# A change to a kernel

A Trainium2 kernel in raw Bass. Each change is traced through the code before it is run; then its result is given, and at the end why.

## The inputs

From the reference program:

~~~python
kernel_name = 'mk_adaln_attn_ffn_d1_seqx_r4_e64c4a'
~~~

The reference program's inputs, by name, type and shape:

~~~text
x: float32 [4, 512, 512]
fside_BxSxS_0: float32 [4, 512, 512]
cond_512: float32 [4, 128]
L0_cond_w: float32 [512]
L0_cond_u: float32 [512]
L0_attn_W_in: float32 [512, 512]
L0_attn_b_in: float32 [512]
L0_attn_W_decay: float32 [512, 512]
L0_attn_b_decay: float32 [512]
L0_attn_W_gate: float32 [512, 512]
L0_attn_b_gate: float32 [512]
L0_attn_W_out: float32 [512, 512]
L0_attn_b_out: float32 [512]
L0_attn_decay_bias: float32 [512]
L0_cond2_w: float32 [512]
L0_cond2_u: float32 [512]
L0_ffn_Wg: float32 [512, 8]
L0_ffn_w1: float32 [8, 512, 2048]
L0_ffn_w2: float32 [8, 2048, 512]
~~~

## The kernel

This version passes the check below. Parts that the changes do not touch are left out, as marked.

~~~python
from contextlib import ExitStack
import math
import concourse.bass as bass
from concourse import mybir
F32 = mybir.dt.float32
F32R = mybir.dt.float32r
BF16 = mybir.dt.bfloat16
I32 = mybir.dt.int32
U32 = mybir.dt.uint32
ALU = mybir.AluOpType
ACT = mybir.ActivationFunctionType
AX = mybir.AxisListType
P = 128
B, T, C = 4, 512, 512
CT = C // P
TT = T // P
NE, DFF, TOPK = 8, 2048, 2
CAP = math.ceil(1.25 * B * T * TOPK / NE)
ST = CAP // P
ROW = C + NE + 1
NO_TOKEN = 1 << 20
CAPV, DEN_MIN = 30.0, 1e-8
FT = DFF // P
FC = 4
NC = FT // FC
PIECES = 2 * FC
W1C, W2C, U1C, U2C, BIN, BGATE, BOUT, BDEC, DBIAS = range(9)
GATE_TILES = [(0, e) for e in range(CT)] + [(m, e) for e in range(CT) for m in (1, 2)]
IN_PSUM = 2
Z_COPIES = len(GATE_TILES) - IN_PSUM
def first_batch(b):
    return isinstance(b, int) and b == 0
def at_least(b, n):
    return not isinstance(b, int) or b >= n
class Steps:
    def __init__(self, eng, sem, base):
        self.eng, self.sem, self.base, self.n = eng, sem, base, 0
    def mark(self, ins):
        ins.then_inc(self.sem, 1)
        self.n += 1
    def wait(self):
        self.eng.wait_ge(self.sem, self.base + self.n)
    def do(self, ins):
        self.mark(ins)
        self.wait()
def build_program(nc, x, fside, cond, w1c, u1c, W_in, b_in, W_decay, b_decay, W_gate, b_gate,
                  W_out, b_out, decay_bias, w2c, u2c, Wg, w1, w2, out):
    slots = nc.dram_tensor("slots", ((NE + 1) * CAP, ROW), F32, kind="Internal").ap()
    out_rows = out.rearrange("b t c -> (b t) c")
    with ExitStack() as ctx:
        def sb(name, shape, dt=F32):
            return ctx.enter_context(nc.sbuf_tensor(name, shape, dt))
        ident = sb("ident", [P, P])
        counts = sb("counts", [P, NE], I32)
        with ExitStack() as phase:
            conditioning_and_routing(nc, phase, ident, counts, slots, out_rows, x, fside, cond, w1c, u1c,
                                     W_in, b_in, W_decay, b_decay, W_gate, b_gate, W_out, b_out,
                                     decay_bias, w2c, u2c, Wg)
        with ExitStack() as phase:
            experts(nc, phase, ident, counts, slots, out_rows, w1, w2)
def conditioning_and_routing(nc, ctx, ident, counts, slots, out_rows, x, fside, cond, w1c, u1c,
                             W_in, b_in, W_decay, b_decay, W_gate, b_gate, W_out, b_out,
                             decay_bias, w2c, u2c, Wg):
    def sb(name, shape, dt=F32):
        return ctx.enter_context(nc.sbuf_tensor(name, shape, dt))
    def ps(name, shape, dt=F32):
        return ctx.enter_context(nc.psum_tensor(name, shape, dt))
    def sem(name):
        return ctx.enter_context(nc.semaphore(name))
# ... lines 70 to 74 left out
    vec = sb("vec", [P, 9, CT])
    wm = sb("wm", [P, 4, CT, C])
    wg = sb("wg", [P, CT, NE])
    tf = sb("tf", [P, B])
# ... lines 79 to 102 left out
    x2_rows = sb("x2_rows", [P, TT, C])
    r2_rows = sb("r2_rows", [P, TT, ROW])
    logit = sb("logit", [P, TT, NE])
    top = sb("top", [P, TT, NE])
# ... lines 107 to 117 left out
    dest = sb("dest", [P, 2, TT], U32)
    ps_f = ps("ps_f", [P, T])
    ps_x = ps("ps_x", [P, T])
    ps_mm = ps("ps_mm", [P, 3, T])
    bank = lambda e: ps_x[:] if e == 1 else ps_mm[:, (0, None, 1, 2)[e], :]
    ps_to = ps("ps_to", [P, C])
    ps_small = ps("ps_small", [P, 512])
    ps_logit = ps_small[:, 0:32].rearrange("p (i e) -> p i e", i=TT)
    ps_pos = ps_small[:, 32:64].rearrange("p (i e) -> p i e", i=TT)
    ps_count = ps_small[:, 64:72]
    ps_decay = ps("ps_decay", [P, 512])[:, 0:B * 2 * CT]
    s_vec, s_w, s_f_in, s_x_in = sem("vec_in"), sem("w_in"), sem("f_in"), sem("x_in")
    s_init, s_x2_out, s_disp = sem("slots_init"), sem("x2_out"), sem("dispatched")
    s_pool_setup, s_template, s_consts = sem("pool_setup"), sem("template"), sem("consts_ready")
    s_setup_v, s_setup_a = sem("setup_dve"), sem("setup_act")
    s_f_tp, s_x_tp, s_k, s_xT = sem("f_transposed"), sem("x_transposed"), sem("k_ready"), sem("xT_ready")
    s_caps, s_ek, s_euk, s_ekv, s_eukv = sem("caps_ready"), sem("ek_ready"), sem("euk_ready"), sem("ekv_ready"), sem("eukv_ready")
    s_bwd, s_scaled, s_den, s_ln, s_rec, s_newton, s_ratio = (
        sem("bwd_done"), sem("scaled_ready"), sem("den_ready"), sem("ln_ready"), sem("recip_ready"),
        sem("newton_ready"), sem("ratio_ready"))
    s_fold, s_vt = sem("fold_steps"), sem("vectors_transposed")
    s_sig1, s_r1, s_mm, s_z, s_gates = sem("sig1_ready"), sem("r1_ready"), sem("mm_done"), sem("z_ready"), sem("gates_ready")
    s_rec_steps, s_y, s_wo, s_x2, s_sig2, s_r2 = (
        sem("recurrence_steps"), sem("y_ready"), sem("wout_done"), sem("x2_ready"), sem("sig2_ready"), sem("r2_ready"))
    s_to, s_ev_x2, s_ev_r2, s_logit = sem("rows_transposed"), sem("x2_rows_ready"), sem("r2_rows_ready"), sem("logits_done")
    s_route, s_shift, s_pexp, s_sel, s_pos, s_dest, s_count = (
        sem("route_steps"), sem("shift_ready"), sem("prob_exp"), sem("sel_ready"), sem("pos_done"), sem("dest_ready"), sem("count_done"))
    N_V = 9
    N_VEC = N_V + 1
    ROUTE_STEPS = 17 + 2 * TT
    vec_cond = z_gate[:, 0, :]
    vec_rows = z_gate[0:N_V * CT, 1, 0:P]
    block = ctx.enter_context(nc.Block())
    def col(b, c, ct):
        return bass.ds(b * (2 * CT) + (c * CT + ct), 1)
    @block.sync
    def _(sp):
        def load_f(b):
            sp.dma_start(f_rows[:], fside[bass.ds(b, 1)].rearrange("o (i p) c -> p (o i) c", p=P)).then_inc(s_f_in, 16)
        def load_x(b):
            sp.dma_start(x_rows[:], x[bass.ds(b, 1)].rearrange("o (i p) c -> p (o i) c", p=P)).then_inc(s_x_in, 16)
        def store(b):
            sp.wait_ge(s_ev_x2, TT * (b + 1))
            sp.dma_start(out_rows[bass.ds(b * T, T)].rearrange("(i p) c -> p i c", p=P), x2_rows[:]).then_inc(s_x2_out, 16)
        load_f(0)
        load_x(0)
        sp.dma_start(vec_cond[:], cond.rearrange("b d -> (b d)").partition_broadcast(P)).then_inc(s_vec, 16)
        for n, v in ((W1C, w1c), (W2C, w2c), (U1C, u1c), (U2C, u2c), (BIN, b_in), (BGATE, b_gate),
                     (BOUT, b_out), (BDEC, b_decay), (DBIAS, decay_bias)):
            sp.dma_start(vec_rows[n * CT:(n + 1) * CT, :], v.rearrange("(t p) -> t p", p=P)).then_inc(s_vec, 16)
        for n, w in enumerate((W_in, W_decay, W_gate, W_out)):
            sp.dma_start(wm[:, n], w.rearrange("(t p) n -> p t n", p=P)).then_inc(s_w, 16)
        sp.dma_start(wg[:], Wg.rearrange("(t p) e -> p t e", p=P)).then_inc(s_w, 16)
        sp.wait_ge(s_template, 2)
        for n in range((NE + 1) * ST):
            sp.dma_start(slots[n * P:(n + 1) * P, :], r2_rows[:, 0, :]).then_inc(s_init, 16)
        with sp.Fori(1, B) as b:
            sp.wait_ge(s_f_tp, b * CT)
            load_f(b)
            sp.wait_ge(s_x_tp, b * CT)
            load_x(b)
        store(0)
        sp.wait_ge(s_f_tp, B * CT)
        load_f(B - 1)
        with sp.Fori(1, B) as b:
            store(b)
        sp.wait_ge(s_f_in, 16 * (B + 1))
        sp.wait_ge(s_x2_out, 16 * B)
        sp.wait_ge(s_init, 16 * (NE + 1) * ST)
    @block.gpsimd
    def _(pool):
        g = nc.gpsimd
        setup = Steps(pool, s_pool_setup, 0)
        setup.mark(g.memset(ident[:], 0.0))
        setup.mark(g.memset(lower[:], 1.0))
        setup.do(g.memset(ones[:], 1.0))
        setup.mark(g.affine_select(out=ident[:], in_=ident[:], compare_op=ALU.not_equal, fill=1.0, base=0,
                                   pattern=[[-1, P]], channel_multiplier=1))
        setup.mark(g.affine_select(out=lower[:], in_=lower[:], compare_op=ALU.is_gt, fill=0.0, base=0,
                                   pattern=[[1, P]], channel_multiplier=-1))
        setup.mark(g.iota(expert_no[:], [[0, TT], [1, NE]], base=0, channel_multiplier=0,
                          allow_small_or_imprecise_dtypes=True))
        setup.mark(g.iota(slot_base[:], [[0, TT], [CAP, NE]], base=0, channel_multiplier=0,
                          allow_small_or_imprecise_dtypes=True))
        setup.mark(g.iota(token_no[:], [[P, B * TT]], base=0, channel_multiplier=1))
        g.memset(carry[:], 0.0).then_inc(s_consts, 1)
        def products(u, ct):
            r = ct % 2
            pool.wait_ge(s_ek, u + 1)
            if not isinstance(u, int) or u >= 2:
                pool.wait_ge(s_den, u - 1)
            g.tensor_tensor(ekv[:, r], ek[:, r], kT[:, r], ALU.mult).then_inc(s_ekv, 1)
            pool.wait_ge(s_euk, u + 1)
            g.tensor_tensor(eukv[:, r, 0], euk[:, r, 0], kT[:, r], ALU.mult)
            g.tensor_tensor(eukv[:, r, 1], euk[:, r, 1], kT[:, r], ALU.mult).then_inc(s_eukv, 1)
        def newton(u, ct):
            r = ct % 2
            for c in range(2):
                pool.wait_ge(s_rec, 2 * u + c + 1)
                g.tensor_tensor(sums[:, r, c, 1], sums[:, r, c, 1], recip0[:, c], ALU.mult)
                g.tensor_tensor(sums[:, r, c, 0], sums[:, r, c, 0], recip0[:, c], ALU.mult).then_inc(s_newton, 1)
        def conditioning(b):
            for s in range(CT + 1):
                if s >= 1:
                    newton(b * CT + (s - 1), s - 1)
                if s < CT:
                    products(b * CT + (s + 1), (s + 1) % CT)
        def dispatch(b):
            pool.wait_ge(s_ev_r2, TT * (b + 1))
            pool.wait_ge(s_dest, b + 1)
            if first_batch(b):
                pool.wait_ge(s_init, 16 * (NE + 1) * ST)
            pool.nop(nofuse=True)
            for i in range(TT):
                for k in range(TOPK):
                    pool.indirect_dma_start(
                        out=slots, out_offset=bass.IndirectOffsetOnAxis(ap=dest[:, k, i:i + 1], axis=0),
                        in_=r2_rows[:, i, :], in_offset=None, bounds_check=NE * CAP - 1, oob_is_err=False,
                    ).then_inc(s_disp, 16)
        products(0, 0)
        conditioning(0)
        conditioning(1)
        with pool.Fori(2, B) as b:
            conditioning(b)
            dispatch(b - 2)
        dispatch(B - 2)
        dispatch(B - 1)
        pool.wait_ge(s_disp, 16 * TT * TOPK * B)
    @block.tensor
    def _(pe):
        def transpose_f(b, ct):
            u = b * CT + ct
            if ct == 0:
                pe.wait_ge(s_f_in, 16 * (b + 1))
            if not (isinstance(u, int) and u == 0):
                pe.wait_ge(s_k, u)
            for i in range(TT):
                last = nc.tensor.transpose(ps_f[:, i * P:(i + 1) * P], f_rows[:, i, ct * P:(ct + 1) * P], ident[:])
            last.then_inc(s_f_tp, 1)
        def transpose_x(b, ct):
            if ct == 0:
                pe.wait_ge(s_x_in, 16 * (b + 1))
                if at_least(b, 2):
                    pe.wait_ge(s_x2, CT * (b - 1))
            if not (first_batch(b) and ct == 0):
                pe.wait_ge(s_xT, b * CT + ct)
            for i in range(TT):
                last = nc.tensor.transpose(ps_x[:, i * P:(i + 1) * P], x_rows[:, i, ct * P:(ct + 1) * P], ident[:])
            last.then_inc(s_x_tp, 1)
        def gate(b, k):
            m, e = GATE_TILES[k]
            if k == 0:
                pe.wait_ge(s_r1, b + 1)
            if k < 3 and at_least(b, 1):
                pe.wait_ge(s_x2, CT * (b - 1) + (1, 3, 4)[k])
            if k >= 3:
                pe.wait_ge(s_z, Z_COPIES * b + k - 2)
            for dt in range(CT):
                last = nc.tensor.matmul(ps_mm[:, k % 3, :], wm[:, m, dt, e * P:(e + 1) * P],
                                        r1T[:, bass.ds(b % 2, 1), dt, :].rearrange("p o t -> p (o t)"),
                                        start=(dt == 0), stop=(dt == CT - 1))
            last.then_inc(s_mm, 1)
        def project(b, x_done):
            for dt in range(CT):
                pe.wait_ge(s_y, CT * b + dt + 1)
                for e in range(CT):
                    if dt == 0 and e == 1:
                        pe.wait_ge(s_xT, CT * x_done)
                    if dt == 0 and e == 2:
                        pe.wait_ge(s_gates, CT * (b + 1))
                    last = nc.tensor.matmul(bank(e), wm[:, 3, dt, e * P:(e + 1) * P], z_gate[:, dt, :],
                                            start=(dt == 0), stop=(dt == CT - 1))
                    if dt == CT - 1:
                        last.then_inc(s_wo, 1)
        def x2_row(b, i):
            if i == 0:
                pe.wait_ge(s_x2, CT * (b + 1))
                if at_least(b, 1):
                    pe.wait_ge(s_ev_r2, TT * b)
            else:
                pe.wait_ge(s_ev_x2, TT * b + i)
            for ct in range(CT):
                last = nc.tensor.transpose(ps_to[:, ct * P:(ct + 1) * P], z_dec[:, ct, i * P:(i + 1) * P], ident[:])
            last.then_inc(s_to, 1)
        def r2_row(b, i):
            if i == 0:
                pe.wait_ge(s_r2, b + 1)
                pe.wait_ge(s_ev_x2, TT * (b + 1))
            else:
                pe.wait_ge(s_ev_r2, TT * b + i)
            for ct in range(CT):
                last = nc.tensor.transpose(ps_to[:, ct * P:(ct + 1) * P], sig[:, ct, i * P:(i + 1) * P], ident[:])
            last.then_inc(s_to, 1)
        def logits(b):
            pe.wait_ge(s_r2, b + 1)
            if at_least(b, 1):
                pe.wait_ge(s_dest, b)
            for i in range(TT):
                for ct in range(CT):
                    last = nc.tensor.matmul(ps_logit[:, i, :], sig[:, ct, i * P:(i + 1) * P], wg[:, ct, :],
                                            start=(ct == 0), stop=(ct == CT - 1))
            last.then_inc(s_logit, 1)
        def places(b):
            pe.wait_ge(s_sel, b + 1)
            for i in range(TT):
                nc.tensor.matmul(ps_pos[:, i, :], lower[:], sel[:, i, :], start=True, stop=False)
                for j in range(i):
                    nc.tensor.matmul(ps_pos[:, i, :], ones[:], sel[:, j, :], start=False, stop=False)
                last = nc.tensor.matmul(ps_pos[:, i, :], ones[:], carry[:], start=False, stop=True)
            last.then_inc(s_pos, 1)
        def step(b, cond, gates, tail):
            if cond:
                transpose_f(b, 1)
            if tail:
                project(b - 2, b if cond else B)
            if cond:
                transpose_f(b, 2)
            for k in range(len(GATE_TILES)):
                if gates:
                    gate(b - 1, k)
                if tail and k < TT:
                    x2_row(b - 2, k)
                if tail and k == 5:
                    logits(b - 2)
                if tail and 5 <= k <= 8:
                    r2_row(b - 2, k - 5)
                if cond and k == 2:
                    transpose_f(b, 3)
                if cond and k == 5:
                    transpose_f(b + 1, 0)
                if cond and 6 <= k <= 9:
                    transpose_x(b, k - 6)
                if tail and k == 9:
                    places(b - 2)
        pe.wait_ge(s_pool_setup, 8)
        pe.wait_ge(s_vec, 16 * N_VEC)
        nc.tensor.transpose(ps_small[:, 0:N_V * CT], vec_rows, ident[0:N_V * CT, 0:N_V * CT]).then_inc(s_vt, 1)
        pe.wait_ge(s_consts, 2)
        transpose_f(0, 0)
        step(0, True, False, False)
        pe.wait_ge(s_w, 16 * 5)
        step(1, True, True, False)
        with pe.Fori(2, B) as b:
            step(b, True, True, True)
        step(B, False, True, True)
        step(B + 1, False, False, True)
        pe.wait_ge(s_dest, B)
        nc.tensor.matmul(ps_count, ones[:], carry[:], start=True, stop=True).then_inc(s_count, 1)
    @block.scalar
    def _(act):
        a = nc.scalar
        def copy_f(b, ct):
            u = b * CT + ct
            act.wait_ge(s_f_tp, u + 1)
            if at_least(u, 2):
                act.wait_ge(s_eukv, u - 1)
            a.activation(kT[:, ct % 2], ps_f[:], ACT.Copy).then_inc(s_k, 1)
        def copy_x(b, ct):
            act.wait_ge(s_x_tp, b * CT + ct + 1)
            if ct == 0 and at_least(b, 2):
                act.wait_ge(s_x2, CT * (b - 1))
            act.nop(nofuse=True)
            a.activation(xT[:, bass.ds(b % 2, 1), ct, :], ps_x[:].rearrange("p (o t) -> p o t", o=1),
                         ACT.Copy).then_inc(s_xT, 1)
        def exps(b, ct):
            u, r = b * CT + ct, ct % 2
            act.wait_ge(s_caps, u + 1)
            a.activation(ek[:, r], ek[:, r], ACT.Exp).then_inc(s_ek, 1)
            a.activation(euk[:, r], euk[:, r], ACT.Exp).then_inc(s_euk, 1)
        def scale(b, ct):
            u, r = b * CT + ct, ct % 2
            if at_least(u, 1):
                act.wait_ge(s_den, u)
            for c in range(2):
                act.wait_ge(s_bwd, 2 * u + c + 1)
                a.activation(scaled[:, c, :, 1:T], sums[:, r, c, :, 1:T], ACT.Copy,
                             scale=one_md2[:, col(b, c, ct)]).then_inc(s_scaled, 1)
        def first_reciprocal(b, ct):
            u, r = b * CT + ct, ct % 2
            act.wait_ge(s_den, u + 1)
            if not isinstance(b, int) or u >= 1:
                act.wait_ge(s_newton, 2 * u)
            for c in range(2):
                a.activation(recip0[:, c], sums[:, r, c, 1], ACT.Ln).then_inc(s_ln, 1)
            for c in range(2):
                act.wait_ge(s_ln, 2 * u + c + 1)
                a.activation(recip0[:, c], recip0[:, c], ACT.Exp, scale=-1.0).then_inc(s_rec, 1)
        def gate_source(k):
            m, e = GATE_TILES[k]
            return (z_in, z_dec, z_gate)[m], (vec[:, BIN, e:e + 1], bdec[:, e:e + 1], vec[:, BGATE, e:e + 1])[m], e
        def gate_sum(b, k):
            if k == 0 and at_least(b, 1):
                act.wait_ge(s_wo, CT * b)
            if k == CT and at_least(b, 1):
                act.wait_ge(s_to, 2 * TT * (b - 1) + TT)
            z, bias, e = gate_source(k)
            act.wait_ge(s_mm, 12 * b + k + 1)
            a.activation(z[:, e], ps_mm[:, k % 3, :], ACT.Identity, bias=bias).then_inc(s_z, 1)
        def inputs(b):
            act.wait_ge(s_z, Z_COPIES * b + CT)
            a.activation(z_in[:], z_in[:], ACT.Silu)
        def gate_functions(b):
            act.wait_ge(s_z, Z_COPIES * (b + 1))
            for k in range(CT, len(GATE_TILES)):
                z, bias, e = gate_source(k)
                if k < Z_COPIES:
                    last = a.activation(z[:, e], z[:, e], ACT.Sigmoid)
                else:
                    act.wait_ge(s_mm, 12 * b + k + 1)
                    last = a.activation(z[:, e], ps_mm[:, k % 3, :], ACT.Sigmoid, bias=bias)
                if GATE_TILES[k][0] == 2:
                    last.then_inc(s_gates, 1)
        def sigmoid_x(b):
            act.wait_ge(s_xT, CT * (b + 1))
            if at_least(b, 1):
                act.wait_ge(s_r1, b)
            if at_least(b, 2):
                act.wait_ge(s_to, 2 * TT * (b - 1))
            act.nop(nofuse=True)
            a.activation(sig[:], xT[:, bass.ds(b % 2, 1)].rearrange("p o c t -> p (o c) t"), ACT.Sigmoid).then_inc(s_sig1, 1)
        def sigmoid_x2(b, r1_done):
            act.wait_ge(s_x2, CT * (b + 1))
            act.wait_ge(s_r1, r1_done)
            if at_least(b, 1):
                act.wait_ge(s_to, 2 * TT * b)
            a.activation(sig[:], z_dec[:], ACT.Sigmoid).then_inc(s_sig2, 1)
        def x2_row(b, i):
            if i == 0 and at_least(b, 1):
                act.wait_ge(s_x2_out, 16 * b)
            act.wait_ge(s_to, 2 * TT * b + i + 1)
            a.activation(x2_rows[:, i], ps_to[:], ACT.Copy).then_inc(s_ev_x2, 1)
        def r2_row(b, i):
            if i == 0 and first_batch(b):
                act.wait_ge(s_init, 16 * (NE + 1) * ST)
            elif i == 0:
                act.wait_ge(s_disp, 16 * TT * TOPK * b)
            act.wait_ge(s_to, 2 * TT * b + TT + i + 1)
            a.activation(r2_rows[:, i, 0:C], ps_to[:], ACT.Copy).then_inc(s_ev_r2, 1)
        def probabilities(b):
            act.wait_ge(s_shift, b + 1)
            a.activation(pe_[:], pe_[:], ACT.Exp).then_inc(s_pexp, 1)
        def step(b, cond, gates, tail):
            def sums_of(ks):
                if gates:
                    for k in ks:
                        gate_sum(b - 1, k)
            def unit(s):
                if cond:
                    copy_f(b if s + 1 < CT else b + 1, (s + 1) % CT)
                    if s >= 1:
                        first_reciprocal(b, s - 1)
                    scale(b, s)
                    exps(b if s + 1 < CT else b + 1, (s + 1) % CT)
            if cond:
                act.preload_act_table_set("natural_log_exp_and_others")
            unit(0)
            unit(1)
            if tail:
                sigmoid_x2(b - 2, b if cond else B)
                act.preload_act_table_set("natural_log_exp_and_others")
            for k in (0, 1, 2):
                sums_of([k])
                if tail:
                    x2_row(b - 2, k)
            unit(2)
            for k in (3, 4, 5, 6):
                sums_of([k])
                if tail and k == 3:
                    x2_row(b - 2, k)
                if tail and k >= 5:
                    r2_row(b - 2, k - 5)
            if cond:
                copy_x(b, 0)
            unit(3)
            for k in (7, 8):
                sums_of([k])
                if tail:
                    r2_row(b - 2, k - 5)
                if cond:
                    copy_x(b, k - 6)
            if tail:
                probabilities(b - 2)
            if cond:
                first_reciprocal(b, CT - 1)
            if gates:
                inputs(b - 1)
            sums_of([9])
            if cond:
                copy_x(b, CT - 1)
            if gates:
                gate_functions(b - 1)
            if cond:
                sigmoid_x(b)
        act.wait_ge(s_setup_v, 1)
        setup = Steps(act, s_setup_a, 0)
        setup.do(a.activation(ew[:], vec[:, W1C:W2C + 1, :], ACT.Exp))
        setup.do(a.activation(ew[:], ew[:], ACT.Exp, scale=-1.0))
        act.wait_ge(s_setup_v, 2)
        setup.do(a.activation(tf[:], tf[:], ACT.Sigmoid))
        act.wait_ge(s_consts, 2)
        copy_f(0, 0)
        exps(0, 0)
        step(0, True, False, False)
        step(1, True, True, False)
        with act.Fori(2, B) as b:
            step(b, True, True, True)
        step(B, False, True, True)
        step(B + 1, False, False, True)
    @block.vector
    def _(dve):
        v = nc.vector
        d0 = lambda b, c, ct, n: ps_decay[:, col(b, c, ct)].to_broadcast([P, n])
        setup = Steps(dve, s_setup_v, 0)
        dve.wait_ge(s_vt, 1)
        setup.do(v.tensor_copy(vec[:].rearrange("p n t -> p (n t)"), ps_small[:, 0:N_V * CT]))
        dve.wait_ge(s_vec, 16 * N_VEC)
        setup.mark(v.tensor_reduce(tf[:], vec_cond.rearrange("p (b d) -> p b d", b=B), AX.X, ALU.add))
        setup.mark(v.tensor_tensor(bdec[:], vec[:, BDEC], vec[:, DBIAS], ALU.add))
        dve.wait_ge(s_setup_a, 3)
        setup.mark(v.tensor_scalar(half_tf[:], tf[:], 0.5, 0.5, ALU.mult, ALU.add))
        setup.mark(v.tensor_scalar(neg_scale[:], tf[:], 0.2, 0.8, ALU.mult, ALU.add))
        setup.wait()
        setup.mark(v.tensor_scalar(neg_scale[:], neg_scale[:], -1.0, None, ALU.mult))
        for b in range(B):
            setup.mark(v.tensor_scalar(decay[:, b * 2 * CT:(b + 1) * 2 * CT], ew[:].rearrange("p c t -> p (c t)"),
                                       half_tf[:, b:b + 1], None, ALU.mult))
        setup.wait()
        setup.mark(v.tensor_copy(ps_decay, decay[:]))
        setup.mark(v.tensor_scalar(one_m[:], decay[:], -1.0, 1.0, ALU.mult, ALU.add))
        setup.wait()
        v.scalar_tensor_tensor(out=one_md2[:], in0=decay[:], scalar=1.0, in1=one_m[:], op0=ALU.add,
                               op1=ALU.mult).then_inc(s_consts, 1)
        v.memset(r2_rows[:], 0.0).then_inc(s_template, 1)
        dve.wait_ge(s_template, 1)
        v.memset(r2_rows[:, 0, C + NE:ROW].bitcast(U32), NO_TOKEN).then_inc(s_template, 1)
        def caps(b, ct):
            u, r = b * CT + ct, ct % 2
            dve.wait_ge(s_k, u + 1)
            if at_least(u, 2):
                dve.wait_ge(s_den, u - 1)
            v.tensor_scalar(ek[:, r], kT[:, r], CAPV, None, ALU.min)
            for c in range(2):
                last = v.tensor_scalar(euk[:, r, c], kT[:, r], vec[:, U1C + c, ct:ct + 1], CAPV, ALU.add, ALU.min)
            last.then_inc(s_caps, 1)
        def backward(b, ct):
            u, r = b * CT + ct, ct % 2
            dve.wait_ge(s_ekv, u + 1)
            if at_least(u, 2):
                dve.wait_ge(s_ratio, u - 1)
            for c in range(2):
                v.tensor_tensor_scan(sums[:, r, c, 1, ::-1], d0(b, c, ct, T), ek[:, r, ::-1], 0.0, ALU.mult, ALU.add)
                v.tensor_tensor_scan(sums[:, r, c, 0, ::-1], d0(b, c, ct, T), ekv[:, r, ::-1], 0.0, ALU.mult, ALU.add).then_inc(s_bwd, 1)
# ... lines 570 to 586 left out
        def ratio(b, ct):
            u, r = b * CT + ct, ct % 2
            for c, dst in enumerate((r1T, ratio2)):
                dve.wait_ge(s_newton, 2 * u + c + 1)
                if ct == 0 and at_least(b, 2):
                    dve.wait_ge(*((s_mm, 12 * (b - 1)) if c == 0 else (s_r2, b - 1)))
                last = v.scalar_tensor_tensor(out=dst[:, bass.ds(b % 2, 1), ct, :],
# ... lines 594 to 597 left out
        def first_out(b):
            dve.wait_ge(s_sig1, b + 1)
            dve.wait_ge(s_ratio, CT * (b + 1))
            r1 = r1T[:, bass.ds(b % 2, 1)].rearrange("p o c t -> p (o c) t")
            v.scalar_tensor_tensor(out=r1, in0=r1, scalar=neg_scale[:, bass.ds(b, 1)], in1=sig[:],
                                   op0=ALU.mult, op1=ALU.mult).then_inc(s_r1, 1)
        def recurrence(b):
            steps = Steps(dve, s_rec_steps, 2 * CT * b)
            for e in range(CT):
                dve.wait_ge(s_gates, CT * b + e + 1)
                steps.do(v.scalar_tensor_tensor(out=z_in[:, e], in0=z_dec[:, e], scalar=1.0, in1=z_in[:, e],
                                                op0=ALU.subtract, op1=ALU.mult))
                steps.do(v.tensor_tensor_scan(z_in[:, e], z_dec[:, e], z_in[:, e], 0.0, ALU.mult, ALU.subtract))
                v.tensor_tensor(z_gate[:, e], z_gate[:, e], z_in[:, e], ALU.mult).then_inc(s_y, 1)
        def residual(b):
            for e in range(CT):
                dve.wait_ge(s_wo, CT * b + e + 1)
                if e == 0:
                    dve.wait_ge(s_y, CT * (b + 1))
                v.scalar_tensor_tensor(out=z_dec[:, e:e + 1], in0=bank(e).rearrange("p (o t) -> p o t", o=1), scalar=vec[:, BOUT, e:e + 1],
                                       in1=xT[:, bass.ds(b % 2, 1), e, :], op0=ALU.add, op1=ALU.add).then_inc(s_x2, 1)
        def second_out(b):
            dve.wait_ge(s_sig2, b + 1)
            v.scalar_tensor_tensor(out=sig[:], in0=ratio2[:, bass.ds(b % 2, 1)].rearrange("p o c t -> p (o c) t"),
                                   scalar=neg_scale[:, bass.ds(b, 1)], in1=sig[:],
                                   op0=ALU.mult, op1=ALU.mult).then_inc(s_r2, 1)
        bc = lambda ap: ap.to_broadcast([P, TT, NE])
        def select(b, st):
            dve.wait_ge(s_logit, b + 1)
# ... lines 627 to 635 left out
            st.do(v.tensor_copy(top_f[:], top_i[:]))
            for k in range(TOPK):
                st.mark(v.tensor_tensor(oh[:, k], expert_no[:], bc(top_f[:, :, k:k + 1]), ALU.is_equal))
            st.wait()
# ... lines 640 to 642 left out
        def place(b, st):
            dve.wait_ge(s_ev_r2, TT * (b + 1))
            st.mark(v.tensor_copy(r2_rows[:, :, C + NE:ROW].bitcast(U32),
                                  token_no[:, bass.ds(b * TT, TT)].rearrange("p (i o) -> p i o", o=1)))
            dve.wait_ge(s_pexp, b + 1)
            st.do(v.tensor_reduce(psum_[:], pe_[:], AX.X, ALU.add))
            st.do(v.reciprocal(psum_[:], psum_[:]))
            st.mark(v.tensor_tensor(r2_rows[:, :, C:C + NE], pe_[:], bc(psum_[:].rearrange("p (i o) -> p i o", o=1)), ALU.mult))
            dve.wait_ge(s_pos, b + 1)
            st.do(v.tensor_scalar(slot_t[:], ps_pos, float(CAP), float(NO_TOKEN), ALU.is_ge, ALU.mult))
            st.do(v.tensor_tensor(slot_f[:], ps_pos, slot_t[:], ALU.add))
            st.do(v.tensor_tensor(slot_f[:], slot_f[:], slot_base[:], ALU.add))
            for k in range(TOPK):
                st.do(v.tensor_tensor(slot_t[:], slot_f[:], oh[:, k], ALU.mult))
                st.do(v.tensor_reduce(dest_f[:, k], slot_t[:], AX.X, ALU.add))
            st.do(v.tensor_tensor(carry[:], carry[:], sel_sum[:], ALU.add))
            if not (first_batch(b)):
                dve.wait_ge(s_disp, 16 * TT * TOPK * b)
            v.tensor_copy(dest[:], dest_f[:]).then_inc(s_dest, 1)
            assert st.n == ROUTE_STEPS, st.n
        dve.wait_ge(s_consts, 2)
        dve.wait_ge(s_pool_setup, 8)
        def step(b, cond, gates, tail):
            st = Steps(dve, s_route, ROUTE_STEPS * (b - 2)) if tail else None
            for s in range(CT):
                if cond:
                    backward(b, s)
                    caps(b if s + 1 < CT else b + 1, (s + 1) % CT)
                if tail and s == 0:
                    residual(b - 2)
                if cond:
                    fold(b, s)
                if tail and s == 1:
                    second_out(b - 2)
                if tail and s == 2:
                    select(b - 2, st)
                if cond and s >= 1:
                    ratio(b, s - 1)
            if cond:
                ratio(b, CT - 1)
            if gates:
                recurrence(b - 1)
            if cond:
                first_out(b)
            if tail:
                place(b - 2, st)
        caps(0, 0)
        step(0, True, False, False)
        step(1, True, True, False)
        with dve.Fori(2, B) as b:
            step(b, True, True, True)
        step(B, False, True, True)
# ... lines 695 to 698 left out
def experts(nc, ctx, ident, counts, slots, out_rows, w1, w2):
    def sb(name, shape, dt=F32):
        return ctx.enter_context(nc.sbuf_tensor(name, shape, dt))
    def ps(name, shape, dt=F32):
        return ctx.enter_context(nc.psum_tensor(name, shape, dt))
    def sem(name):
        return ctx.enter_context(nc.semaphore(name))
    FW = FC * P
# ... lines 707 to 709 left out
    w2h, w2l = sb("w2h", [P, 2, FC, C], F32R), sb("w2l", [P, 2, FC, C], F32R)
    rows = sb("rows", [P, ST, ROW])
    xh, xl = sb("xh", [P, 2, CT, CAP], F32R), sb("xl", [P, 2, CT, CAP], F32R)
    hh, hl = sb("hh", [P, 2, CAP], F32R), sb("hl", [P, 2, CAP], F32R)
    y = sb("y", [P, ST, C])
    gate = sb("gate", [P, ST])
    token = sb("token", [P, ST], U32)
    ps_y = ps("ps_y", [P, ST, C])
    ps_h = ps("ps_h", [P, 2, 512])
    ps_t = ps("ps_t", [P, CT, P])
    s_w, s_rows = [sem("weights_in_even"), sem("weights_in_odd")], sem("rows_in")
    s_wh, s_wl = sem("weights_high"), sem("weights_low")
    s_tp, s_xh, s_xl = sem("rows_transposed2"), sem("x_high"), sem("x_low")
    s_h, s_hh, s_hl, s_f = sem("hidden_done"), sem("hidden_high"), sem("hidden_low"), sem("hidden_used")
    s_y, s_ya, s_yv = sem("y_done"), sem("y_even"), sem("y_odd")
    s_gate, s_token, s_add = sem("gate_ready"), sem("token_ready"), sem("rows_added")
    s_y0 = sem("y_cleared")
    SPLIT_AT = {0: range(0, 0), 1: range(0, 3), 2: range(3, 7), 3: range(7, 8)}
    TURN_AT = {3: 0, 5: 1, 7: 2, 9: 3, 11: 4}
    CLASSES = (3, 4, 5)
    def piece(n, high, low, ring):
        if n < CT:
            return high[0][:, ring, n], low[0][:, ring, n], raw1[:, ring, n]
        return high[1][:, ring, n - CT], low[1][:, ring, n - CT], raw2[:, ring, n - CT]
    def by_class(eng, e, body):
        n = eng.value_load(counts[0:1, bass.ds(e, 1)], min_val=0, max_val=B * T)
        with eng.If(n < CLASSES[0] * P + 1):
            body(CLASSES[0])
        with eng.Else():
            with eng.If(n < CLASSES[1] * P + 1):
                body(CLASSES[1])
            with eng.Else():
                body(CLASSES[2])
    block = ctx.enter_context(nc.Block())
    @block.sync
    def _(sp):
        def weights(e, c):
            sp.dma_start(raw1[:, c % 2], w1[bass.ds(e, 1), :, c * FW:(c + 1) * FW].rearrange("o (t p) f -> p (o t) f", p=P)).then_inc(s_w[c % 2], 16)
            sp.dma_start(raw2[:, c % 2], w2[bass.ds(e, 1), c * FW:(c + 1) * FW, :].rearrange("o (t p) n -> p (o t) n", p=P)).then_inc(s_w[c % 2], 16)
        def load_rows(e):
            sp.dma_start(rows[:], slots[bass.ds(e * CAP, CAP)].rearrange("(i p) c -> p i c", p=P)).then_inc(s_rows, 16)
        def expert(e):
            for c in range(NC):
                if not (isinstance(e, int) and c < 2):
                    sp.wait_ge(s_wl, PIECES * (e * NC + (c - 1)))
                weights(e, c)
                if c == 1:
                    sp.wait_ge(s_tp, ST * (e + 1))
                    sp.wait_ge(s_gate, e + 1)
                    sp.wait_ge(s_token, e + 1)
                    load_rows(e + 1)
        load_rows(0)
        expert(0)
        with sp.Fori(1, NE) as e:
            expert(e)
        sp.wait_ge(s_wl, PIECES * (NE * NC - 1))
        weights(0, 0)
        sp.wait_ge(s_w[0], 32 * (NE * NC // 2 + 1))
        sp.wait_ge(s_w[1], 32 * (NE * NC // 2))
        sp.wait_ge(s_rows, 16 * (NE + 1))
    @block.gpsimd
    def _(pool):
        nc.gpsimd.memset(y[:], 0.0).then_inc(s_y0, 1)
        def expert(e, first):
            pool.wait_ge(s_rows, 16 * (e + 1))
            if not first:
                pool.wait_ge(s_add, 16 * ST * e)
            pool.nop(nofuse=True)
            nc.gpsimd.tensor_copy(token[:], rows[:, :, C + NE:ROW].bitcast(U32).rearrange("p i o -> p (i o)")).then_inc(s_token, 1)
            pool.wait_ge(s_token, e + 1)
            pool.wait_ge(s_ya, e + 2)
            pool.wait_ge(s_yv, e + 2)
            pool.wait_ge(s_y0, 1)
            pool.nop(nofuse=True)
            for i in range(ST):
                pool.indirect_dma_start(
                    out=out_rows, out_offset=bass.IndirectOffsetOnAxis(ap=token[:, i:i + 1], axis=0),
                    in_=y[:, i, :], in_offset=None, bounds_check=B * T - 1, oob_is_err=False,
                    compute_op=ALU.add).then_inc(s_add, 16)
        expert(0, True)
        with pool.Fori(1, NE) as e:
            expert(e, False)
        pool.wait_ge(s_add, 16 * ST * NE)
    @block.tensor
    def _(pe):
        def turn(e, i):
            pe.wait_ge(s_rows, 16 * (e + 1))
            if not (isinstance(e, int) and i == 0):
                pe.wait_ge(s_xl, ST * e + i)
            for ct in range(CT):
                last = nc.tensor.transpose(ps_t[:, ct, :], rows[:, i, ct * P:(ct + 1) * P], ident[:])
            last.then_inc(s_tp, 1)
        def up(e, par, f, t):
            g = e * NC + f // FC
            if f % FC == 0:
                pe.wait_ge(s_wl, PIECES * (g + 1))
            if f == 0:
                pe.wait_ge(s_xl, ST * (e + 1))
            hidden = e * FT + f
            pe.wait_ge(s_hl, hidden + 1)
            r, j = (f // FC) % 2, f % FC
            parts = ((0, t * P // 2), (t * P // 2, t * P)) if t * P > 512 else ((0, t * P),)
            for n, (lo, hi) in enumerate(parts):
                for dt in range(CT):
                    wcol = slice(j * P, (j + 1) * P)
                    o = ps_h[:, n, 0:hi - lo]
                    nc.tensor.matmul(o, w1h[:, r, dt, wcol], xh[:, par, dt, lo:hi], start=(dt == 0), stop=False)
                    nc.tensor.matmul(o, w1h[:, r, dt, wcol], xl[:, par, dt, lo:hi], start=False, stop=False)
                    last = nc.tensor.matmul(o, w1l[:, r, dt, wcol], xh[:, par, dt, lo:hi], start=False, stop=(dt == CT - 1))
            last.then_inc(s_h, 1)
        def down(e, f, t):
            if f == 0:
                pe.wait_ge(s_ya, e + 1)
                pe.wait_ge(s_yv, e + 1)
            pe.wait_ge(s_hl, e * FT + f + 2)
            r, j = (f // FC) % 2, f % FC
            for i in range(t):
                tok = slice(i * P, (i + 1) * P)
                nc.tensor.matmul(ps_y[:, i, :], hh[:, f % 2, tok], w2h[:, r, j], start=(f == 0), stop=False)
                nc.tensor.matmul(ps_y[:, i, :], hl[:, f % 2, tok], w2h[:, r, j], start=False, stop=False)
                last = nc.tensor.matmul(ps_y[:, i, :], hh[:, f % 2, tok], w2l[:, r, j], start=False, stop=(f == FT - 1))
            last.then_inc(s_y if f == FT - 1 else s_f, 1)
        for i in range(ST):
            turn(0, i)
        with pe.Fori(0, NE // 2) as pair:
            for par in range(2):
                e = pair * 2 + par
                def body(t):
                    up(e, par, 0, t)
                    for f in range(FT):
                        if f + 1 < FT:
                            up(e, par, f + 1, t)
                        if f in TURN_AT:
                            turn(e + 1, TURN_AT[f])
                        down(e, f, t)
                by_class(pe, e, body)
    @block.scalar
    def _(act):
        a = nc.scalar
        def token_high(e, par, i):
            act.wait_ge(s_tp, ST * e + i + 1)
            a.activation(xh[:, par, :, i * P:(i + 1) * P], ps_t[:], ACT.Copy).then_inc(s_xh, 1)
        def weight_high(e, c, n):
            ring = c % 2
            if n == 0:
                act.wait_ge(s_w[ring], 32 * (e * (NC // 2) + (c // 2 + 1)))
            h, _, raw = piece(n, (w1h, w2h), (w1l, w2l), ring)
            a.activation(h, raw, ACT.Copy).then_inc(s_wh, 1)
        act.sem_inc(s_ya, 1)
        for n in range(PIECES):
            weight_high(0, 0, n)
        for i in range(ST):
            token_high(0, 0, i)
        with act.Fori(0, NE // 2) as pair:
            for par in range(2):
                e = pair * 2 + par
                def body(t):
                    for f in range(FT):
                        hidden = e * FT + f
                        act.wait_ge(s_h, hidden + 1)
                        if f >= 2:
                            act.wait_ge(s_f, e * (FT - 1) + (f - 1))
                        half = t * P // 2
                        if t * P > 512:
                            a.activation(hh[:, f % 2, 0:t * P].rearrange("p (n s) -> p n s", n=2), ps_h[:, :, 0:half], ACT.Relu).then_inc(s_hh, 1)
                        else:
                            a.activation(hh[:, f % 2, 0:t * P], ps_h[:, 0, 0:t * P], ACT.Relu).then_inc(s_hh, 1)
                        c = f // FC
                        for n in SPLIT_AT[f % FC]:
                            if n == 0 and c > 0:
                                act.wait_ge(s_f, e * (FT - 1) + c * FC)
                            weight_high(e, c + 1, n)
                        if f in TURN_AT:
                            token_high(e + 1, 1 - par, TURN_AT[f])
                    act.wait_ge(s_y, e + 1)
                    act.wait_ge(s_gate, e + 1)
                    act.wait_ge(s_y0, 1)
                    act.wait_ge(s_token, e + 1)
                    for i in range(0, t, 2):
                        last = a.activation(y[:, i], ps_y[:, i, :], ACT.Copy, scale=gate[:, i:i + 1])
                    last.then_inc(s_ya, 1)
                by_class(act, e, body)
    @block.vector
    def _(dve):
        v = nc.vector
        def token_low(e, par, i):
            dve.wait_ge(s_xh, ST * e + i + 1)
            s = slice(i * P, (i + 1) * P)
            v.tensor_tensor(xl[:, par, :, s], ps_t[:], xh[:, par, :, s].bitcast(F32), ALU.subtract).then_inc(s_xl, 1)
        def weight_low(g, ring, n):
            dve.wait_ge(s_wh, PIECES * g + n + 1)
            h, l, raw = piece(n, (w1h, w2h), (w1l, w2l), ring)
            v.tensor_tensor(l, raw, h.bitcast(F32), ALU.subtract).then_inc(s_wl, 1)
        dve.sem_inc(s_hl, 1)
        dve.sem_inc(s_yv, 1)
        for n in range(PIECES):
            weight_low(0, 0, n)
        for i in range(ST):
            token_low(0, 0, i)
        with dve.Fori(0, NE // 2) as pair:
            for par in range(2):
                e = pair * 2 + par
                dve.wait_ge(s_rows, 16 * (e + 1))
                dve.wait_ge(s_ya, e + 1)
                dve.wait_ge(s_yv, e + 1)
                v.tensor_copy(gate[:], rows[:, :, bass.ds(e + C, 1)].rearrange("p i o -> p (i o)")).then_inc(s_gate, 1)
                def body(t):
                    for f in range(FT):
                        dve.wait_ge(s_hh, e * FT + f + 1)
                        half = t * P // 2
                        if t * P > 512:
                            o, src, high = (z.rearrange("p (n s) -> p n s", n=2) if k else z for k, z in
                                            ((1, hl[:, f % 2, 0:t * P]), (0, ps_h[:, :, 0:half]), (1, hh[:, f % 2, 0:t * P].bitcast(F32))))
                        else:
                            o, src, high = hl[:, f % 2, 0:t * P], ps_h[:, 0, 0:t * P], hh[:, f % 2, 0:t * P].bitcast(F32)
                        v.scalar_tensor_tensor(out=o, in0=src, scalar=0.0, in1=high, op0=ALU.max, op1=ALU.subtract).then_inc(s_hl, 1)
                        c = f // FC
                        for n in SPLIT_AT[f % FC]:
                            weight_low(e * NC + (c + 1), (c + 1) % 2, n)
                        if f in TURN_AT:
                            token_low(e + 1, 1 - par, TURN_AT[f])
                    dve.wait_ge(s_y, e + 1)
                    dve.wait_ge(s_gate, e + 1)
                    dve.wait_ge(s_y0, 1)
                    dve.wait_ge(s_token, e + 1)
                    for i in range(1, t, 2):
                        last = v.tensor_scalar(y[:, i], ps_y[:, i, :], gate[:, i:i + 1], None, ALU.mult)
                    last.then_inc(s_yv, 1)
                by_class(dve, e, body)
_INS = ["x", "fside_BxSxS_0", "cond_512", "L0_cond_w", "L0_cond_u", "L0_attn_W_in", "L0_attn_b_in",
        "L0_attn_W_decay", "L0_attn_b_decay", "L0_attn_W_gate", "L0_attn_b_gate", "L0_attn_W_out",
        "L0_attn_b_out", "L0_attn_decay_bias", "L0_cond2_w", "L0_cond2_u", "L0_ffn_Wg", "L0_ffn_w1", "L0_ffn_w2"]
def kernel(**inputs):
# ... lines 943 to 948 left out
    for name in _INS:
        a = _np.ascontiguousarray(inputs[name])
        arrays[f"in_{name}_dram"] = a
        args.append(nc.dram_tensor(f"in_{name}_dram", a.shape, _mybir.dt.from_np(a.dtype), kind="ExternalInput").ap())
    args.append(nc.dram_tensor("out_0_dram", (B, T, C), _mybir.dt.float32, kind="ExternalOutput").ap())
# ... lines 954 to 957 left out
~~~

## The check

Each version is built for the chip and then run in the instruction-level simulator with its race detector on. The run must end, and the outputs must be finite and agree with the reference within bounds. A version can fail by a data race, a semaphore race, a deadlock, NaN or inf, wrong values, a read of memory that it has not written, or a refusal by the build. The simulator fills memory that was never written with NaN and refuses most reads of bytes that still belong to an earlier tile. The race detector takes semaphore waits and drains, with what follows from them, as order. Queue order serves between TensorE's matmuls and transposes, except in the row-tile case below; on another engine it does not order a compute instruction's write after an earlier compute instruction's read, whatever the distance. It also counts as data races, when nothing orders them, two engines on one PSUM bank and 32-partition quadrant, reads included; two matmuls from different row tiles of one tiling mode into one bank and quadrant; and two Pool instructions in which different Q7 cores both read or both write the same 16 partitions, the cores being counted from each operand's start partition. A wait on an engine's compute instruction covers its earlier compute instructions. Most reads of SBUF or PSUM bytes last written under another tensor's name are refused, padding included.

## Change 1, to the kernel above

~~~diff
--- before.py
+++ after.py
@@ -159,23 +159,32 @@
         def store(b):
             sp.wait_ge(s_ev_x2, TT * (b + 1))
             sp.dma_start(out_rows[bass.ds(b * T, T)].rearrange("(i p) c -> p i c", p=P), x2_rows[:]).then_inc(s_x2_out, 16)
+        def load_w(n):
+            sp.dma_start(wm[:, n], (W_in, W_decay, W_gate, W_out)[n].rearrange("(t p) n -> p t n", p=P)).then_inc(s_w, 16)
+        def clear_slots(first, last):
+            for e in range(first, last):
+                sp.dma_start(slots[e * CAP:(e + 1) * CAP, :].rearrange("(p i) c -> p i c", i=ST),
+                             r2_rows[:, 0:1, :].to_broadcast([P, ST, ROW])).then_inc(s_init, 16)
         load_f(0)
         load_x(0)
-        sp.dma_start(vec_cond[:], cond.rearrange("b d -> (b d)").partition_broadcast(P)).then_inc(s_vec, 16)
-        for n, v in ((W1C, w1c), (W2C, w2c), (U1C, u1c), (U2C, u2c), (BIN, b_in), (BGATE, b_gate),
-                     (BOUT, b_out), (BDEC, b_decay), (DBIAS, decay_bias)):
-            sp.dma_start(vec_rows[n * CT:(n + 1) * CT, :], v.rearrange("(t p) -> t p", p=P)).then_inc(s_vec, 16)
-        for n, w in enumerate((W_in, W_decay, W_gate, W_out)):
-            sp.dma_start(wm[:, n], w.rearrange("(t p) n -> p t n", p=P)).then_inc(s_w, 16)
+        load_w(0)
+        load_w(1)
+        sp.wait_ge(s_f_tp, CT)
+        load_f(1)
+        load_w(2)
+        load_w(3)
         sp.dma_start(wg[:], Wg.rearrange("(t p) e -> p t e", p=P)).then_inc(s_w, 16)
+        sp.wait_ge(s_x_tp, CT)
+        load_x(1)
         sp.wait_ge(s_template, 2)
-        for n in range((NE + 1) * ST):
-            sp.dma_start(slots[n * P:(n + 1) * P, :], r2_rows[:, 0, :]).then_inc(s_init, 16)
-        with sp.Fori(1, B) as b:
+        clear_slots(0, NE // 2)
+        for b in range(2, B):
             sp.wait_ge(s_f_tp, b * CT)
             load_f(b)
             sp.wait_ge(s_x_tp, b * CT)
             load_x(b)
+            if b == 2:
+                clear_slots(NE // 2, NE + 1)
         store(0)
         sp.wait_ge(s_f_tp, B * CT)
         load_f(B - 1)
@@ -183,7 +192,7 @@
             store(b)
         sp.wait_ge(s_f_in, 16 * (B + 1))
         sp.wait_ge(s_x2_out, 16 * B)
-        sp.wait_ge(s_init, 16 * (NE + 1) * ST)
+        sp.wait_ge(s_init, 16 * (NE + 1))
     @block.gpsimd
     def _(pool):
         g = nc.gpsimd
@@ -226,7 +235,7 @@
             pool.wait_ge(s_ev_r2, TT * (b + 1))
             pool.wait_ge(s_dest, b + 1)
             if first_batch(b):
-                pool.wait_ge(s_init, 16 * (NE + 1) * ST)
+                pool.wait_ge(s_init, 16 * (NE + 1))
             pool.nop(nofuse=True)
             for i in range(TT):
                 for k in range(TOPK):
@@ -448,7 +457,7 @@
             a.activation(x2_rows[:, i], ps_to[:], ACT.Copy).then_inc(s_ev_x2, 1)
         def r2_row(b, i):
             if i == 0 and first_batch(b):
-                act.wait_ge(s_init, 16 * (NE + 1) * ST)
+                act.wait_ge(s_init, 16 * (NE + 1))
             elif i == 0:
                 act.wait_ge(s_disp, 16 * TT * TOPK * b)
             act.wait_ge(s_to, 2 * TT * b + TT + i + 1)
@@ -471,14 +480,18 @@
             if cond:
                 act.preload_act_table_set("natural_log_exp_and_others")
             unit(0)
+            sums_of([0])
+            if tail:
+                x2_row(b - 2, 0)
             unit(1)
+            sums_of([1])
             if tail:
+                x2_row(b - 2, 1)
                 sigmoid_x2(b - 2, b if cond else B)
                 act.preload_act_table_set("natural_log_exp_and_others")
-            for k in (0, 1, 2):
-                sums_of([k])
-                if tail:
-                    x2_row(b - 2, k)
+            sums_of([2])
+            if tail:
+                x2_row(b - 2, 2)
             unit(2)
             for k in (3, 4, 5, 6):
                 sums_of([k])
@@ -508,6 +521,10 @@
                 gate_functions(b - 1)
             if cond:
                 sigmoid_x(b)
+        act.dma_start(vec_cond[:], cond.rearrange("b d -> (b d)").partition_broadcast(P)).then_inc(s_vec, 16)
+        for n, vector in ((W1C, w1c), (W2C, w2c), (U1C, u1c), (U2C, u2c), (BIN, b_in), (BGATE, b_gate),
+                          (BOUT, b_out), (BDEC, b_decay), (DBIAS, decay_bias)):
+            act.dma_start(vec_rows[n * CT:(n + 1) * CT, :], vector.rearrange("(t p) -> t p", p=P)).then_inc(s_vec, 16)
         act.wait_ge(s_setup_v, 1)
         setup = Steps(act, s_setup_a, 0)
         setup.do(a.activation(ew[:], vec[:, W1C:W2C + 1, :], ACT.Exp))
@@ -547,7 +564,7 @@
         setup.wait()
         v.scalar_tensor_tensor(out=one_md2[:], in0=decay[:], scalar=1.0, in1=one_m[:], op0=ALU.add,
                                op1=ALU.mult).then_inc(s_consts, 1)
-        v.memset(r2_rows[:], 0.0).then_inc(s_template, 1)
+        v.memset(r2_rows[:, 0], 0.0).then_inc(s_template, 1)
         dve.wait_ge(s_template, 1)
         v.memset(r2_rows[:, 0, C + NE:ROW].bitcast(U32), NO_TOKEN).then_inc(s_template, 1)
         def caps(b, ct):
~~~

### Trace

1. The diff, hunk by hunk.
- SP: `load_w` and `clear_slots` are new. The weight loads (`wm`, `s_w`) are split around `load_f(1)`. The 45 clears become 9 (`slots`, source `r2_rows[:, 0:1, :]`, `s_init`), four before the loop and five inside it at b = 2. The loop is now `for b in range(2, B)`.
- SP, Pool, ACT: the `s_init` waits go from 16*45 to 16*9.
- ACT `step`: `gate_sum` 0 to 2 and `x2_row` 0 to 2 move between the units (`ps_mm`, `ps_to`, `x2_rows`).
- ACT: issues the ten `s_vec` DMAs.
- DVE: the template memset covers only `r2_rows[:, 0]`.

2. Are the clear operands right? CAP = ceil(1.25*4*512*2/8) = 640 and ST = 5. The destination `"(p i) c -> p i c"` is [128, 5, 521], each row named once. The source repeats by a zero step in its middle dimension; the Trainium skill (DMA page) allows a repeated source and forbids only repeated destinations. Partition stays dim 0. Nine DMAs cover blocks 0 to 8 of `slots` and add 144, which matches 16*(NE+1).

3. Does the smaller memset leave bytes unwritten? Rows 1 to 3 get columns 0 to 511 from ACT `r2_row`, and 512 to 520 from `place`. `dispatch` waits for `s_ev_r2` and `s_dest`, both after these writes. Row 0 gets its token on `dve.wait_ge(s_template, 1)`, and SP waits for 2. Closed.

4. Does the SP start hang? `sp.wait_ge(s_f_tp, CT)` needs PE past `s_vec` 160, which ACT issues before its own first wait, and past `s_consts`, from Pool and DVE. `transpose_f(0, 0..3)` need only `load_f(0)` and ACT copies. `load_f(1)` follows, so `transpose_f(1, 0)` at k = 5 of step 0 gets `s_f_in` 32. Then `transpose_x(0, ·)` gives `s_x_tp` 4 and `load_x(1)` goes out. PE asks for `s_w` 80 only before step 1, and all five loads are out by then. No cycle.

5. Does the ACT move hang? Middle step b = 2. After `unit(0)`, `gate_sum(1, 0)` needs `s_wo` 4 and `s_mm` 13. PE runs `transpose_f(2,1)`, `project(0)`, `transpose_f(2,2)`; the last needs `s_k` 10, given by `copy_f(2,1)` in `unit(0)`. `gate(1,0)` needs `s_x2` 1, from `residual(0)` after `caps(2,1)`, which needs that same copy. `x2_row(0,0)` needs `s_x2` 4, from the same residual. `unit(1)` then needs `transpose_f(2,2)`, done. `transpose_f(2,3)` follows gate 2 and `x2_row(0,2)`, which needs `s_ev_x2` 2, now supplied before `unit(2)`. In step 1, `gate(0,0)` needs `s_k` 6, also from `unit(0)`. The body of `fold` is left out, but its place after `residual` is unchanged. Nothing printed closes a cycle.

6. Who orders the late clears against the first overwrite of their source? `clear_slots(4, 9)` reads `r2_rows[:, 0]` after SP issues `load_x(2)`, that is after `s_x_tp` 8. ACT `r2_row` writes `r2_rows[:, i, 0:C]`. Its guard is `if i == 0 and first_batch(b): act.wait_ge(s_init, ...)`. `first_batch` is `isinstance(b, int) and b == 0`. The tail of batch 0 runs inside `with act.Fori(2, B) as b`, called as `r2_row(b - 2, ...)`. The loop variable is a run-time value, as the helpers' `isinstance` tests and the diff's own switch to `range` for `if b == 2` indicate. So the test is False when the code is built, and the `elif` emits `s_disp >= 16*TT*TOPK*0`, which is 0 and met at once. Calls with ints have tails 2 and 3. The `s_init` wait is therefore never emitted on ACT. The same holds for Pool: `dispatch(b - 2)`, `dispatch(2)`, `dispatch(3)`.

7. What ordered this before? All 45 clears stood on SP ahead of `load_f(1)`. PE waits for that load's `s_f_in` 32 in step 0, and a wait for a load's full count covers that queue's earlier DMAs on the same DMA engines under the check. Everything in step 2 follows. Physically the DMA page gives a related order: when a later descriptor completes, earlier ones on that engine and queue have finished reading.

8. Does a later load still cover the late clears? SP order at b = 2: `load_f(2)`, `load_x(2)`, five clears. The next covering DMA is `load_f(3)`, after `s_f_tp` 12. Its first waiter is PE `transpose_f(3, 0)` on `s_f_in` 64, at k = 5 of step 2. At that k the order is `gate(1,5)`, `logits(0)`, `r2_row(0,0)`, and only then `transpose_f(b + 1, 0)`. So the `s_to` that releases ACT's `r2_row(0,0)` precedes the covering wait. ACT's own order is `sums_of([5])`, `r2_row(0,0)`, and `copy_f(3,0)` only later, in `unit(3)`. The earlier `s_x_in` 48 covers only up to `load_x(2)`, issued before these clears. No wait orders the clears' read of row 0, columns 0 to 511, before ACT's write.

9. The remaining places. The first four clears precede `load_f(2)`, whose `s_f_in` 48 is awaited in step 1, so they are covered. `places(0)` at k = 9 comes after `s_f_in` 64, so `dest` and `dispatch(0)` follow the late clears through `s_pos`; the `slots` writes are then ordered. The open pair is the read of `r2_rows[:, 0]` against ACT's write. Were the copy overtaken, the token column would still be intact, since `place` writes it after `s_pos`.

10. Weighing: steps 2 to 5 close. Step 8 leaves a DMA read and an ACT write of the same SBUF bytes with no order, because the written `s_init` guard is dead in the run-time loop and the clears moved behind the load that had covered them. The forecast is a data race on row 0 of `r2_rows`. The doubt is in how the loop variable is typed.

Verdict before the run: it fails with a data race (chance of passing: 17 in 100).

### Result

The version failed with a data race.

~~~text
RaceCondition: Single-core race (core 0)
WRITE(r2_rows) without proper synchronization with prior op READ(r2_rows) that updates slots_init to 144, but this WRITE only waited on slots_init >= 64. The prior op is SDMA packets on HWDGE queue of SP (qSPDynamicHW) engines 0,1,2,3,4,5,6,7,8,9,10,11,12,13,14,15 (#19 on engine 0).
Prior Instruction I-76 :  SP DMACopy out=[dt.float32@slots_set+2667520:[[521, 640], [1, 1], [1, 521]]] in=[dt.float32@r2_rows_set:[[2084, 128], [0, 5], [1, 521]]] queue=qSPDynamicHW mode=Copy oob_is_err=True cce_op=AluOpType.bypass single_packet=False ant_dge_precooked=False  update:S[slots_init]+=16
Current Instruction I-1522 : ACT Activation wait:S[rows_transposed]>=R[Activation_tmp_1519] out=[dt.float32@r2_rows_set:[[2084, 128], [1, 512]]] in=[dt.float32@ps_to_set:[[512, 128], [1, 512]], 0, 1, 0] func=ActivationFunctionType.Copy  update:S[r2_rows_ready]++1
~~~

## Trying a fix

Steps 6 and 8 found it: I-76 is a clear after `load_x(2)`, I-1522 is `r2_row`, and `slots_init >= 64` is the first four clears. The repair tried here emits the 144 wait despite the run-time `b`, also in Pool's `dispatch`, which has the same dead test.

~~~diff
--- before.py
+++ after.py
@@ -235,6 +235,5 @@
             pool.wait_ge(s_ev_r2, TT * (b + 1))
             pool.wait_ge(s_dest, b + 1)
-            if first_batch(b):
-                pool.wait_ge(s_init, 16 * (NE + 1))
+            pool.wait_ge(s_init, 16 * (NE + 1))
             pool.nop(nofuse=True)
             for i in range(TT):
@@ -457,7 +456,6 @@
             a.activation(x2_rows[:, i], ps_to[:], ACT.Copy).then_inc(s_ev_x2, 1)
         def r2_row(b, i):
-            if i == 0 and first_batch(b):
+            if i == 0:
                 act.wait_ge(s_init, 16 * (NE + 1))
-            elif i == 0:
                 act.wait_ge(s_disp, 16 * TT * TOPK * b)
             act.wait_ge(s_to, 2 * TT * b + TT + i + 1)
~~~

ACT now waits for all nine clears before `r2_row(0, 0)`, so their reads of row 0 precede its write, and `s_ev_r2` carries that order to DVE. Pool waits for the same count before scattering. SP issues the last five clears after `s_x_tp` 8, reached in step 1, so no cycle arises. Later batches find 144 already met. What remains is a second fault in the moved ACT steps or loads, hidden until now. Chance of passing: 88 in 100.

The patched version passed the check.

The run confirms that emitting the `s_init` wait removes the race; the patched version was not run on a chip. It cures the fault: ACT cannot overwrite the source before all nine clears have completed. It gives up overlap between the late clears and `r2_row(0, 0)`. Pool's new wait was not tested alone and adds no order, since `s_ev_r2` already carries ACT's wait; so the repair did not have to emit it there.

## Why change 1 failed

The deciding rule is that within one ring, which is one queue of one DMA engine, a later packet's write comes after an earlier packet's read. A completed load on the same rings therefore covers the reads of the clears issued ahead of it, and of none behind it. In the starting kernel `load_f(1)` gave that cover, with the guard just as dead.

Nothing printed orders the pair on a chip either. Torn rows would likely stay in empty slots whose `NO_TOKEN` the bounds check drops, so harm to the output is unclear (not run).

The trace in hindsight. The forecast was right. Steps 6 and 8 decided it, and the passing patched version bears them out.

Step 9 is false in "since `place` writes it after `s_pos`": the token copy stands before `dve.wait_ge(s_pos, b + 1)` and follows `s_ev_r2` 4. That still comes after PE's wait for `s_f_in` 64, so the conclusion holds. Step 8's "The earlier `s_x_in` 48" is true of the load's place on SP but not of the wait: PE waits for it at k = 6, after `r2_row(0,0)` at k = 5. Step 1 counts `gate_sum` 2 and `x2_row` 2 as moved; they stay between `unit(1)` and `unit(2)`. Step 9's order for the `slots` writes rests on PE's wait for `s_f_in` 64, not on ring order alone, which does not put a later write after an earlier one; the message names only the source.

Step 6's reading of the loop variable was inferred before the run; the register operand in I-1522's wait, and the count of 64 where an emitted guard would have given 144, bear it out. Step 5 touches a left-out body, that of `fold`, and says so; the verdict does not rest on it.

To carry over. When a change moves DMAs behind a load that used to cover them, check that an emitted wait still orders them before what overwrites their source: a guard under `isinstance(b, int) and b == 0` is left out for a run-time loop variable.
